# Elementwise-weighted attention, gated scan and top-two mixture-of-experts layer

A Trainium2 kernel in raw Bass, and a series of changes to it. Each change is traced through the code, then its result is given.

The kernel handles four units of tokens, each with eight attention steps, a normalization, a gated scan, a second normalization and a top-two choice of experts. TensorE, the vector engine and the scalar engine walk a schedule of beats: `BEAT` places a unit's steps, and `FFN_RATES` places the pieces of the expert iterations. Unit 0 is sent densely through all sixteen experts, with its inputs multiplied into `weighed`, while units 1 to 3 are scattered by gpsimd into blocks of slots, run as routed groups and gathered back for `combine`. TensorE writes PSUM banks such as `ring`, `acc`, `side` and `turn`, the vector and scalar engines evacuate them, and sync issues most loads and the output stores. Counting semaphores such as `hid_done`, `act_done`, `res_read` and `stored` order the engines and protect the rotating buffers.

## The inputs

The reference program's inputs, by name, type and shape:

~~~text
x: float32 [4, 1, 1024, 64]
L0_tok_d_gamma_batched: float32 [1024, 1024]
L0_tok_Wq: float32 [64, 64]
L0_tok_bq: float32 [64]
L0_tok_Wk: float32 [64, 64]
L0_tok_bk: float32 [64]
L0_tok_Wv: float32 [64, 64]
L0_tok_bv: float32 [64]
L0_tok_Wo: float32 [64, 64]
L0_tok_bo: float32 [64]
L0_tok_prelu_a: float32 []
L0_attn_Wx: float32 [64, 128]
L0_attn_bx: float32 [128]
L0_attn_Wbc: float32 [64, 256]
L0_attn_bbc: float32 [256]
L0_attn_Wd: float32 [64, 128]
L0_attn_bd: float32 [128]
L0_attn_Wy: float32 [128, 64]
L0_attn_by: float32 [64]
L0_ffn_gate_w: float32 [64, 16]
L0_ffn_gate_b: float32 [16]
L0_ffn_w1: float32 [16, 64, 128]
L0_ffn_w2: float32 [16, 64, 128]
L0_ffn_w3: float32 [16, 128, 64]
~~~

## The kernel

This version passes the check below. Parts that the changes do not touch are left out, as marked.

~~~python
from contextlib import ExitStack
import concourse.bass as bass
from concourse import mybir
F32 = mybir.dt.float32
BF16 = mybir.dt.bfloat16
I32 = mybir.dt.int32
ALU = mybir.AluOpType
ACT = mybir.ActivationFunctionType
AX_X = mybir.AxisListType.X
PE_ENGINE = mybir.EngineType.PE
SP_ENGINE = mybir.EngineType.SP
P = 128
NB, T, D = 4, 1024, 64
CH = 128
NE, HID = 16, 128
HALVES, UNITS = 2, 4
LAST = UNITS - 1
BH = NB // HALVES
CW = T // 2
JT = T // P
UT = BH * CW // P
TT = UT // BH
STEPS = JT
ALL_STEPS = UNITS * STEPS
DENSE_UNIT = 0
PARTS = UNITS - 1
GB = 4
PAIRS = GB // 2
OWN = NE
OWN_GROUPS = OWN // GB
SHARED = 2 * UT
GROUPS = (OWN + SHARED) // GB
ROUTED = PARTS * GROUPS
def part_of(u):
    return u - 1
def part_and_group(n):
    return divmod(n, GROUPS)
SHARED_NO = {n: i for i, n in enumerate(n for n in range(ROUTED) if part_and_group(n)[1] >= OWN_GROUPS)}
SHARED_AT = {i: n for n, i in SHARED_NO.items()}
DENSE = 2 * NE
ALL_GROUPS = ROUTED + DENSE
EPS = 1e-5
LAST_TILES = 4
COMBINES = UT // LAST_TILES
D0, X0, B0, C0, SSMCOLS = 0, 128, 256, 384, 512
BK, BQ, BX, BB, BC, BD, PRELU, BO, BY, NVEC = 0, 1, 2, 3, 4, 5, 6, 7, 8, 9
NEG_A, NEG_BO, HALF_BD, NDER = 0, 1, 2, 3
VW, VB, VO, VCOLS = 0, 128, 256, 320
BEAT = {
    "relu": (1, 1), "sq1": (4, 4), "std1": (4, 4), "tanh_table": (0, 10), "turned": (6, 6), "tanh": (11, 8),
    "keep": (12, 8), "half": (22, 22), "sqrt_table": (11, 15), "sq2": (18, 17), "std2": (19, 17), "h": (21, 18),
    "center1": (3, 1), "turn": (6, 7), "d": (7, 7), "x": (8, 8), "b": (10, 10), "c": (12, 12), "out": (15, 14),
    "center2": (16, 16), "turn_h": (21, 17), "count": (24, 22), "owner_row": (31, 23), "prelu": (1, 0),
    "var1": (3, 0), "scale1": (5, 0), "xs": (9, 8), "bx": (13, 10), "scan0": (13, 12), "scan1": (13, 13),
    "read": (13, 13), "residual": (14, 14), "var2": (19, 17), "scale2": (19, 17), "logits": (19, 17),
    "mark0": (21, 17), "one0": (21, 17), "mark1": (23, 19), "one1": (23, 21), "place": (24, 22), "slots": (25, 23),
    "spread": (29, 23), "owners": (32, 27), "weights": (24, 36), "dispatch": (25, 0), "x_turn": (23, 2),
    "x_taken": (27, 2), "given_turn0": (26, 2), "given_taken0": (28, 4), "given_turn1": (28, 2),
    "given_taken1": (29, 2),
}
ROUTING = ("count", "owner_row", "place", "slots", "spread", "owners")
DENSE_WORK = ("dispatch", "x_turn", "x_taken", "given_turn0", "given_taken0", "given_turn1", "given_taken1")
MIX_LAG = 1
MIX_BUFS = 3
PV_LAG = 3
UB = 2 * STEPS
BEATS = UNITS * UB - 2 + PV_LAG + max(last for _, last in BEAT.values()) + 1
PROJ1_BEATS = {5: "V", 7: "K0", 8: "Q0", 9: "K1", 10: "Q1"}
GATE_W_BEAT = 12
SLOT_BUFS = 4
ACT_BUFS = 4
RES_LAG = 3
WEIGHTS_AFTER = (-1, -1, -1, -1, 3, 3, 5, 7, 9, 10, 11, 15)
FFN_BEAT = 66
FFN_RATES = (2, 2, 0, 1, 2, 2, 5, 3, 4, 4, 1, 5, 4, 2, 5, 3, 2, 3, 5, 4, 3, 5, 4, 2)
POOL_ORDER = ("n0", "n1", "s1", "n2", "s2", "n3", "s3", "g1", "g2", "g3")
PIECES = 4
WEIGHT_BUFS = 8
RES_BUFS = 4
GIVEN_LOADS = 4
DENSE_RUNS = (12, 0, 0, 20)
FIRST_TURN = 23
def items():
    order, e = [], 0
    for r, n in enumerate(DENSE_RUNS):
        order += [("dense", k) for k in range(e, e + n)]
        e += n
        if r < PARTS:
            order += [("routed", g) for g in range(r * GROUPS, (r + 1) * GROUPS)]
    return order
ITEMS = items()
ROUTED_POS = [ITEMS.index(("routed", g)) for g in range(ROUTED)]
DENSE_POS = [ITEMS.index(("dense", k)) for k in range(DENSE)]
COMBINE_AFTER = (35, 37, 39, 43, 49, 58)
WARM = 50
WARM2 = 20
def unit_end(u):
    return UB * (u + 1) - 2 + PV_LAG
def due(name, m):
    units = range(1, UNITS) if name in ROUTING else (DENSE_UNIT,) if name in DENSE_WORK else range(UNITS)
    return [u for u in units if m - unit_end(u) == BEAT[name][u == LAST]]
def scores_at(m):
    step = m // 2 if m % 4 == 2 else (m + 1) // 2
    return [step] if m % 4 in (2, 3) and 0 < step < ALL_STEPS else []
def pv_at(m):
    step = 2 * (m // 4 - 1) + m % 4
    return [step] if m % 4 < 2 and 0 <= step < ALL_STEPS else []
def expert_pieces_at(m):
    k = m - FFN_BEAT
    if not 0 <= k < len(FFN_RATES):
        return []
    first = sum(FFN_RATES[:k])
    return [divmod(i, PIECES) for i in range(first, first + FFN_RATES[k])]
def result_iteration(p):
    kind, k = ITEMS[p]
    return p + RES_LAG + (kind == "dense" and k % 2 == 0)
def results_at(n):
    return [p for p in range(ALL_GROUPS) if result_iteration(p) == n]
END_AT = tuple(result_iteration(DENSE_POS[(c + 1) * NE - 1]) for c in range(2))
TURN_AT = (max(END_AT[0] + 1, FIRST_TURN), END_AT[1])
ADD_AT = (TURN_AT[0] + 1, TURN_AT[1])
EARLY_PIECES = sum(len(expert_pieces_at(m)) for m in range(BEATS))
def out_order():
    order = []
    routed = [(u, m) for u in range(1, UNITS) for m in range(COMBINES)]
    for n in range(ALL_GROUPS + RES_LAG + 1):
        order += [part for part, at in zip(routed, COMBINE_AFTER) if at == n]
        if n in ADD_AT:
            order.append((DENSE_UNIT, ADD_AT.index(n)))
    return order
OUT_ORDER = out_order()
def build_layer(nc, xT, dgT, wqk, vecs, wssm, wgate, rows, wvo, wy, w12, w3, out):
    with ExitStack() as ctx:
        def sb(name, shape, dt=F32):
            return ctx.enter_context(nc.sbuf_tensor(name, shape, dt))
        def sem(name):
            return ctx.enter_context(nc.semaphore(name))
        slots_dram = [nc.dram_tensor(f"slots{r}", [GROUPS * GB * P, D], F32).ap() for r in range(PARTS)]
        given_dram = nc.dram_tensor("given", [BH, NE, CW], F32).ap()
        results_dram = [nc.dram_tensor(f"results{r}", [GROUPS * GB * P, D], F32).ap() for r in range(PARTS)]
# ... lines 141 to 213 left out
        ring = ctx.enter_context(nc.psum_tensor("ring", [P, 4, CW], F32))
        acc = ctx.enter_context(nc.psum_tensor("acc", [P, CW], F32))
        side = ctx.enter_context(nc.psum_tensor("side", [P, 2, CW], F32))
        turn = ctx.enter_context(nc.psum_tensor("turn", [P, CW], F32))
# ... lines 218 to 261 left out
        def unit_of(u):
            return u // 2, u % 2
        def load_of_dg(th, j):
            return ld_dg[4 * th + j // 2]
        def rows_b(b):
            return slice(b * D, (b + 1) * D)
        def result_bank(n):
            return turn[:, 0:GB * D]
        sum_bank = acc[:, 0:CW // 2]
        slots_bank = side[:, 0, 0:PAIRS * P]
        def turned_sum(c):
            return side[:, 1, 0:GB * D]
        def count_bank(u):
            return (side[:, 1] if u == LAST else turn)[:, 0:(UT + 1) * NE]
        def owner_bank(u):
            return (side[0:1, 1] if u == LAST else turn[0:1])[:, CW - SHARED:CW]
        def own_expert(block):
            return NE - 1 - block
        def hidden_banks(n):
            return ring[:, 2 * (n % 2):2 * (n % 2) + 2, :]
        def tiles(bank):
            return bank.rearrange("p (i d) -> p i d", d=D)
        KQ_ORDER = ("K0", "Q0", "K1", "Q1")
        def kq_bank(hh, name):
            if hh == 0:
                return side[:, 0 if name[0] == "K" else 1, :]
            return {"K0": turn[:, :], "Q0": side[:, 0, :], "K1": side[:, 1, :], "Q1": turn[:, :]}[name]
        def v_bank(hh, c):
            return (turn[:, :], acc[:, :])[c] if hh == 0 else side[:, c, :]
        def kq_part(hh, name):
            c = int(name[1])
            return kq[:, hh, 0 if name[0] == "K" else 1, c * CW:(c + 1) * CW]
        @block.sync
        def _(sp):
            def load_x(hh, c):
                sp.dma_start(xs[:, hh, c * CW:(c + 1) * CW],
                             xT[hh * BH:(hh + 1) * BH, :, c * CW:(c + 1) * CW].rearrange("b d t -> (b d) t")
                             ).then_inc(ld_x[hh][c], 16)
            def load_dg(th, jj):
                sp.dma_start(dg[:, th, 2 * jj:2 * jj + 2, :],
                             dgT[2 * jj * P:(2 * jj + 2) * P, th * CW:(th + 1) * CW]
                             .rearrange("(a p) t -> p a t", p=P)).then_inc(ld_dg[4 * th + jj], 16)
            sp.dma_start(wqk_sb[:, :], wqk).then_inc(ld_wqk, 16)
            load_x(0, 0)
            sp.dma_start(wvo_sb, wvo).then_inc(ld_wvo, 16)
            sp.dma_start(vec[:, :], vecs).then_inc(ld_vec, 16)
            load_dg(0, 0)
            load_x(0, 1)
# ... lines 310 to 312 left out
            load_x(1, 1)
            sp.dma_start(wgate_sb[:, :], wgate).then_inc(ld_small, 16)
            sp.dma_start(wssm_sb[:, :], wssm).then_inc(ld_small, 16)
            sp.dma_start(row[:, :], rows).then_inc(ld_small, 16)
            sp.dma_start(wy_sb[:, :], wy).then_inc(ld_small, 16)
            for jj in range(4):
                load_dg(1, jj)
            sp.wait_ge(consts, 1)
            for r in range(PARTS):
                flat = slots_dram[r].rearrange("(p z c) e -> p z (c e)", p=P, c=256 // D)
                sp.dma_start(flat, zeros[:, :].unsqueeze(1).broadcast_to([P, flat.shape[1], 256])).then_inc(zeroed, 16)
            for r in (0, D):
                sp.dma_start(w12_sb[r:r + D, :, :], w12.rearrange("(e d) c -> d e c", d=D)).then_inc(ld_w12, 16)
            sp.dma_start(w3_sb[:, :], w3).then_inc(ld_w3, 16)
            def store_given():
                sp.wait_ge(given_done, BH)
                for b in range(BH):
                    sp.dma_start(given_dram[b], given_t[:, b, :]).then_inc(given_stored, 16)
            def spread_given(i):
                sp.wait_ge(mixed_done, ALL_STEPS - STEPS if i < GIVEN_LOADS // 2 else ALL_STEPS)
                e = slice(i * NE // GIVEN_LOADS, (i + 1) * NE // GIVEN_LOADS)
                for b in range(BH):
                    sp.dma_start(weighed[rows_b(b), e, :],
                                 given_dram[b, e, :].unsqueeze(0).broadcast_to([D, NE // GIVEN_LOADS, CW])).then_inc(ld_given[i], 16)
            def load_slots(n):
                r, g = part_and_group(n)
                if g == 0:
                    sp.wait_ge(scattered[r], 16 * 2 * UT)
                if n >= SLOT_BUFS:
                    sp.wait_ge(sturned, n - SLOT_BUFS + 1)
                sp.dma_start(slots[:, n % SLOT_BUFS, :, :],
                             slots_dram[r][g * GB * P:(g + 1) * GB * P, :]
                             .rearrange("(n p) c -> p n c", p=P)).then_inc(ld_slots[n % SLOT_BUFS], 16)
            def load_weights(k):
                r, g = part_and_group(SHARED_AT[k])
                if g == OWN_GROUPS:
                    sp.wait_ge(owner_done, r + 1)
                _, owner = nc.values_load_multi_w_load_instructions(
                    owner_i[0:1, k * GB:(k + 1) * GB], engines=[SP_ENGINE], min_val=0, max_val=NE - 1,
                    skip_runtime_bounds_check_because="the owner of a block is at most NE - 1")
                if k >= WEIGHT_BUFS:
                    sp.wait_ge(hid_done, ROUTED_POS[SHARED_AT[k - WEIGHT_BUFS]] + 1)
                for j in range(GB):
                    sp.dma_start(w12_shared[rows_b(j % 2), k % WEIGHT_BUFS, j // 2, :],
                                 w12[bass.ds(owner[j] * D, D), :]).then_inc(ld_shared[k % WEIGHT_BUFS], 16)
            store_given()
            sp.wait_ge(given_stored, 16 * BH)
            for i in range(GIVEN_LOADS // 2):
                spread_given(i)
            for k in range(len(SHARED_NO)):
                if WEIGHTS_AFTER[k] < 0:
                    load_weights(k)
            for i in range(GIVEN_LOADS // 2, GIVEN_LOADS):
                spread_given(i)
            for n in range(ROUTED):
                load_slots(n)
                for k in range(len(SHARED_NO)):
                    if WEIGHTS_AFTER[k] == n:
                        load_weights(k)
            def out_tiles(u, i0, n_tiles, b):
                hh, c = unit_of(u)
                t0, nt = c * TT + i0 // BH, n_tiles // BH
                sp.dma_start(
                    out[hh * BH + b, t0 * P:(t0 + nt) * P, :].rearrange("(t p) d -> p t d", p=P),
                    h[:, u, i0:i0 + n_tiles, :].rearrange("p (t b) d -> p t b d", b=BH)[:, :, b, :]).then_inc(out_done, 16)
            done = 0
            for u, m in OUT_ORDER:
                if u == DENSE_UNIT:
                    sp.wait_ge(summed, m + 1)
                else:
                    done += 1
                    sp.wait_ge(combined, done)
                for b in range(BH):
                    out_tiles(u, m * LAST_TILES, LAST_TILES, b)
            sp.wait_ge(out_done, 16 * BH * len(OUT_ORDER))
        @block.gpsimd
        def _(pool):
            n = [0]
            def link(ins):
                n[0] += 1
                ins.then_inc(consts_pool, 1)
                pool.wait_ge(consts_pool, n[0])
            link(pool.memset(ones_f[:, :], 1.0))
            link(pool.memset(ones[:, :], 1.0))
# ... lines 397 to 413 left out
            link(pool.iota(iota_i[:, :], [[P, NE]], 0, P))
            pool.tensor_copy(block_at[:, :], iota_i[0:SHARED, :]).then_inc(consts, 1)
            def scale_rows(u):
                pool.wait_ge(raw_taken, u + 1)
                pool.wait_ge(scale_done, u + 1)
                pool.tensor_tensor(n2[:, u % 2], n2[:, u % 2], stats[:, 1, 2, :].unsqueeze(2).broadcast_to([P, UT, D]),
                                   ALU.mult).then_inc(norm_done[1], 1)
            def scatter(u):
                r = part_of(u)
                pool.wait_ge(zeroed, 16 * PARTS)
                pool.wait_ge(norm_done[1], u + 1)
                pool.wait_ge(slot_done, r + 1)
                for i in range(UT):
                    for k in range(2):
                        pool.indirect_dma_start(
                            out=slots_dram[r], out_offset=bass.IndirectOffsetOnAxis(ap=slot_i[:, r, k, i:i + 1], axis=0),
                            in_=n2[:, u % 2, i, :], in_offset=None).then_inc(scattered[r], 16)
            def gather(u):
                r = part_of(u)
                for i in range(RES_BUFS):
                    pool.wait_ge(stored[i], 16 * ((r + 1) * GROUPS // RES_BUFS))
                for i in range(UT):
                    for k in range(2):
                        pool.indirect_dma_start(
                            out=back_v[:, r, i, k, :], out_offset=None, in_=results_dram[r],
                            in_offset=bass.IndirectOffsetOnAxis(ap=slot_i[:, r, k, i:i + 1], axis=0)
                        ).then_inc(gathered[r * COMBINES + i // LAST_TILES], 16)
            for name in POOL_ORDER:
                u = int(name[1])
                if name[0] == "n":
                    scale_rows(u)
                elif name[0] == "s":
                    scatter(u)
                else:
                    gather(u)
        @block.scalar
        def _(s):
            def take_kq(hh, name):
                n = 4 * hh + KQ_ORDER.index(name)
                s.wait_ge(kq_proj, n + 1)
                col = BK if name[0] == "K" else BQ
                s.activation(kq_part(hh, name), kq_bank(hh, name), ACT.Identity, bias=vec[:, col:col + 1]).then_inc(kq_done, 1)
            def relus(u):
                s.wait_ge(pv_done, (u + 1) * STEPS)
                if u >= 1:
                    s.wait_ge(c_done, u)
                if u >= 2:
                    s.wait_ge(h2_done, u - 1)
                s.activation(hT[:, u % 2, :], acc[:, :], ACT.Relu, bias=vec[:, BO:BO + 1]).then_inc(relu_done, 1)
                s.activation(relu_neg[:, :], acc[:, :], ACT.Relu, scale=-1.0, bias=der[:, NEG_BO:NEG_BO + 1]).then_inc(relu_done, 1)
# ... lines 464 to 478 left out
            def take_raw(u):
                s.wait_ge(cen_done[1], u + 1)
                if u == 2:
                    s.wait_ge(x_turned, 1)
                if u > 2:
                    s.wait_ge(scattered[part_of(u - 2)], 16 * 2 * UT)
                s.activation(n2[:, u % 2].rearrange("p i d -> p (i d)"), side[:, 1, :], ACT.Copy).then_inc(raw_taken, 1)
            def norm_std(which, u):
                s.wait_ge(var_done[which], u + 1)
                s.activation(stats[:, which, 1, :], stats[:, which, 0, :], ACT.Sqrt, scale=1.0 / D,
                             bias=eps[:, 0:1]).then_inc(std_done[which], 1)
            def load_table(u, n, func):
                s.activation(spare[:, 4 * u + n:4 * u + n + 1], eps[:, :], func)
            def take_turned(u):
                s.wait_ge(turned, u + 1)
                s.activation(nT[:, :], turn[:, :], ACT.Copy).then_inc(nT_done, 1)
            def take_d(u):
                s.wait_ge(d_done, u + 1)
                if u >= 1:
                    s.wait_ge(wy_done, u)
                    s.wait_ge(scan_done, 2 * u)
                s.activation(tnh[:, :, :], side[:, :, :], ACT.Tanh, scale=0.5, bias=der[:, HALF_BD:HALF_BD + 1]).then_inc(tanh_done, 1)
                s.wait_ge(tanh_done, u + 1)
                s.activation(drive[:, :, :], tnh[:, :, :], ACT.Copy, scale=0.5, bias=0.5).then_inc(sig_done, 1)
            def take_keep(u):
                s.activation(keep[:, :, :], tnh[:, :, :], ACT.Copy, scale=-0.5, bias=0.5).then_inc(keep_done, 1)
            def take_h(u):
                s.wait_ge(h2_done, u + 1)
                s.activation(h[:, u].rearrange("p i d -> p (i d)"), side[:, 1, :], ACT.Copy).then_inc(h_done, 1)
            def take_x(u):
                s.wait_ge(x_turned, 1)
                s.activation(nT2[:, :], turn[:, :], ACT.Copy).then_inc(nT2_done, 1)
            def take_given(b):
                s.wait_ge(given_turned, b + 1)
                s.activation(given_t[:, b, :], turn[0:NE, :], ACT.Copy).then_inc(given_done, 1)
            def take_sum(c):
                s.wait_ge(res_done, DENSE_POS[(c + 1) * NE - 1] + 1)
                s.activation(sum_t[:, c, :], sum_bank, ACT.Copy).then_inc(sum_done, 1)
            def half_tanhs(u):
                s.wait_ge(diff_done, u + 1)
                s.activation(half_tanh[:, u], diff[:, u], ACT.Tanh, scale=0.5).then_inc(half_done, 1)
            def take_slots(n):
                s.wait_ge(sturned, n + 1)
                if n >= 2:
                    s.wait_ge(hid_done, ROUTED_POS[n - 2] + 1)
                s.activation(slots_t[:, n % 2].rearrange("p n c -> p (n c)"), slots_bank, ACT.Copy).then_inc(sin_done, 1)
            def silus(n):
                s.wait_ge(hid_done, n + 1)
                if n >= 2:
                    s.wait_ge(act_done, n - 1)
                s.activation(silu[:, n % 2], hidden_banks(n)[:, :, 0:PAIRS * P], ACT.Silu).then_inc(silu_done, 1)
            def take_result(n):
                s.wait_ge(res_done, ROUTED_POS[n] + 1)
                if n >= RES_BUFS:
                    s.wait_ge(stored[n % RES_BUFS], 16 * (n // RES_BUFS))
                s.activation(res[:, n % RES_BUFS].rearrange("p n d -> p (n d)"), result_bank(n), ACT.Copy).then_inc(res_read, 1)
                r, g = part_and_group(n)
                s.wait_ge(res_read, n + 1)
                s.dma_start(results_dram[r][g * GB * P:(g + 1) * GB * P, :]
                            .rearrange("(n p) d -> p n d", p=P), res[:, n % RES_BUFS]).then_inc(stored[n % RES_BUFS], 16)
            def expert_piece(n, piece):
                if piece == 0 and n < ALL_GROUPS and ITEMS[n][0] == "routed":
                    take_slots(ITEMS[n][1])
                if piece == 2 and 1 <= n <= ALL_GROUPS:
                    silus(n - 1)
                if piece == 3:
                    for p in results_at(n):
                        if ITEMS[p][0] == "routed":
                            take_result(ITEMS[p][1])
                if piece == 3 and n in END_AT:
                    take_sum(END_AT.index(n))
            s.wait_ge(consts_pool, 1)
            s.activation(spare[:, 0:1], ones_f[:, :], ACT.Tanh)
            s.wait_ge(ld_vec, 16)
            s.wait_ge(der_done, 1)
# ... lines 554 to 596 left out
        def _(pe):
            def warm_up(n):
                for i in range(n):
                    pe.matmul(ring[:, 0, 0:P], ones[:, :], ones[:, :], start=True, stop=True)
            def project_kq(hh, name):
# ... lines 602 to 604 left out
                if hh == 0 and c == 1:
                    pe.wait_ge(kq_done, 1 if name == "K1" else 2)
                if hh == 1 and name == "K0":
                    pe.wait_ge(v_done, 1)
# ... lines 609 to 616 left out
            def project_v(hh, c):
                pe.wait_ge(wv_done, 2 if c == 0 else 3)
                if hh == 1:
                    pe.wait_ge(kq_done, 4)
                pe.wait_ge(ld_x[hh][c], 16)
                for j in range(JT // 2):
                    x0 = c * CW + j * P
                    mm = pe.matmul(v_bank(hh, c)[:, j * P:(j + 1) * P], xs[:, hh, x0:x0 + P], wv[:, :], start=True, stop=True)
                mm.then_inc(v_proj, 1)
# ... lines 626 to 642 left out
            def pv(step):
# ... lines 644 to 654 left out
                mm.then_inc(pv_done, 1)
            def center1(u):
                pe.wait_ge(prelu_done, u + 1)
                if u == 0:
# ... lines 659 to 670 left out
            def turn_norm(u):
                pe.wait_ge(norm_done[0], u + 1)
                rows_ = n1[:, :, :].rearrange("p (t b) d -> p t (b d)", b=BH)
                for t in range(TT):
                    mm = pe.transpose(turn[:, t * P:(t + 1) * P], rows_[:, t, :], ident[:, :])
                mm.then_inc(turned, 1)
            def product(col, done):
                for b in range(BH):
                    mm = pe.matmul(side[:, b, :], wssm_sb[rows_b(b), col:col + CH], nT[rows_b(b), :], start=True, stop=True)
                mm.then_inc(done, 1)
            def product_d(u):
                pe.wait_ge(nT_done, u + 1)
                if u == 0:
                    pe.wait_ge(ld_small, 64)
                    pe.wait_ge(kq_done, 8)
                    pe.wait_ge(gate_w_done, 1)
                else:
                    pe.wait_ge(logits_done, u)
                    pe.wait_ge(h_done, u)
                product(D0, d_done)
            def product_x(u):
                pe.wait_ge(tanh_done, u + 1)
                product(X0, x_done)
            def product_b(u):
                pe.wait_ge(xs_done, u + 1)
                product(B0, b_done)
            def product_c(u):
                pe.wait_ge(bx_done, u + 1)
                product(C0, c_done)
            def ssm_out(u):
                pe.wait_ge(read_done, u + 1)
                for b in range(BH):
                    mm = pe.matmul(side[rows_b(b), 0, :], wy_sb[:, :], read[:, b, :], start=True, stop=True)
                mm.then_inc(wy_done, 1)
            def center2(u):
                pe.wait_ge(hT2_done, u + 1)
                for t in range(TT):
# ... lines 708 to 713 left out
                mm.then_inc(raw_done, 1)
            def turn_h(u):
                pe.wait_ge(raw_taken, u + 1)
                for t in range(TT):
                    mm = pe.transpose(side[:, 1, t * P:(t + 1) * P], hT[:, u % 2, t * P:(t + 1) * P], ident[:, :])
                mm.then_inc(h2_done, 1)
            def count(u):
                r = part_of(u)
                pe.wait_ge(chosen_done, r + 1)
# ... lines 723 to 735 left out
            def owner_rows(u):
                r = part_of(u)
                pe.wait_ge(spread_done, r + 1)
                pe.wait_ge(count_read, r + 1)
                pe.matmul(owner_bank(u), owner_col[0:SHARED, :], ident[0:SHARED, 0:SHARED],
                          start=True, stop=True).then_inc(owner_row, 1)
            owner = {}
            def turn_slots(n):
# ... lines 744 to 752 left out
            def turn_x(u):
                pe.wait_ge(norm_done[1], u + 1)
                pe.wait_ge(nT_done, u + 2)
                rows_ = n2[:, u % 2].rearrange("p (t b) d -> p t (b d)", b=BH)
                for t in range(TT):
                    mm = pe.transpose(turn[:, t * P:(t + 1) * P], rows_[:, t, :], ident[:, :])
                mm.then_inc(x_turned, 1)
            def hidden(p, q):
# ... lines 761 to 763 left out
                if g >= OWN_GROUPS and q == 0:
                    if g == OWN_GROUPS:
                        pe.wait_ge(owner_done, r + 1)
                    _, owner[n] = nc.values_load_multi_w_load_instructions(
                        owner_i[0:1, k * GB:(k + 1) * GB], engines=[PE_ENGINE], min_val=0, max_val=NE - 1,
                        skip_runtime_bounds_check_because="the owner of a block is at most NE - 1")
                    pe.wait_ge(ld_shared[k % WEIGHT_BUFS], 16 * GB * (k // WEIGHT_BUFS + 1))
                pe.wait_ge(sin_done, n + 1)
                if p >= 2:
# ... lines 773 to 784 left out
            def result(p):
# ... lines 786 to 791 left out
                else:
                    pe.wait_ge(res_read, n)
                pe.wait_ge(act_done, p + 1)
                for k in range(GB):
# ... lines 796 to 800 left out
            def turn_given(b):
                pe.wait_ge(dispatch_done, 1)
                if b == 0:
                    pe.wait_ge(nT2_done, 1)
                else:
                    pe.wait_ge(given_done, b)
                for t in range(TT):
                    mm = pe.transpose(turn[0:NE, t * P:(t + 1) * P], dispatch[:, 0, t * BH + b, :], ident[:, :])
                mm.then_inc(given_turned, 1)
            def hidden_dense(p):
                c, e = divmod(ITEMS[p][1], NE)
                if p == 0:
                    pe.wait_ge(ld_w12, 32)
                    pe.wait_ge(mixed_done, ALL_STEPS)
                if c == 0:
                    pe.wait_ge(weighed_done, e + 1)
                if p >= 2:
                    pe.wait_ge(act_done, p - 1)
                cols = slice(c * PAIRS * P, (c + 1) * PAIRS * P)
                for part in range(2):
                    for b in range(BH):
                        x = weighed[rows_b(b), e, cols] if part else nT2[rows_b(b), cols]
                        mm = pe.matmul(hidden_banks(p)[:, b, part * PAIRS * P:(part + 1) * PAIRS * P],
                                       w12_sb[rows_b(b), e, part * HID:(part + 1) * HID], x, start=True, stop=True)
                mm.then_inc(hid_done, 1)
            def result_dense(p):
                c, e = divmod(ITEMS[p][1], NE)
                if c == 0 and e == 0:
                    pe.wait_ge(ld_w3, 16)
                    pe.wait_ge(relu_done, 2 * UNITS)
                if c == 1 and e == 0:
# ... lines 832 to 837 left out
            def turn_sum(c):
# ... lines 839 to 847 left out
                mm.then_inc(sum_turned, 1)
            def expert_piece(n, piece):
                if piece == 0 and n < ALL_GROUPS and ITEMS[n][0] == "routed":
                    turn_slots(ITEMS[n][1])
                if piece == 1 and 1 <= n <= ALL_GROUPS:
                    if ITEMS[n - 1][0] == "routed":
                        for q in range(PAIRS):
                            hidden(n - 1, q)
                    else:
                        hidden_dense(n - 1)
                if piece == 2:
                    for p in results_at(n):
                        (result if ITEMS[p][0] == "routed" else result_dense)(p)
                if piece == 3 and n in TURN_AT:
                    turn_sum(TURN_AT.index(n))
# ... lines 863 to 923 left out
        def _(dve):
            steps = [0]
            def link(ins):
                steps[0] += 1
                ins.then_inc(dve_step, 1)
                dve.wait_ge(dve_step, steps[0])
            def row_of(r, n):
                return r[:, :].unsqueeze(1).broadcast_to([P, n, r.shape[1]])
            def take_v(hh, c):
                dve.wait_ge(v_proj, 2 * hh + c + 1)
                dve.tensor_tensor(v[:, hh, c * JT // 2:(c + 1) * JT // 2].rearrange("p j b d -> p (j b) d"),
                                  tiles(v_bank(hh, c)), row_of(row_v, JT), ALU.add).then_inc(v_done, 1)
            def mix(step):
                u, j = divmod(step, STEPS)
                if u < 2 and j % 2 == 0:
                    dve.wait_ge(load_of_dg(u, j), 16)
                dve.wait_ge(scores_done, step + 1)
                if step >= MIX_BUFS:
                    dve.wait_ge(pv_done, step - MIX_BUFS + 1)
                r = 2 * (step % 2)
                dve.tensor_tensor(mixed[:, step % MIX_BUFS], ring[:, r:r + 2, :],
                                  dg[:, u % 2, j, :].unsqueeze(1).broadcast_to([P, BH, CW]), ALU.mult).then_inc(mixed_done, 1)
            def prelu(u):
                dve.wait_ge(relu_done, 2 * u + 2)
                dve.scalar_tensor_tensor(out=hT[:, u % 2, :], in0=relu_neg[:, :], scalar=der[:, NEG_A:NEG_A + 1],
                                         in1=hT[:, u % 2, :], op0=ALU.mult, op1=ALU.add).then_inc(prelu_done, 1)
            def norm_var(which, u):
                dve.wait_ge(squared[which], 1)
                dve.tensor_reduce(stats[:, which, 0, :], squares[:, :, :], AX_X, ALU.add).then_inc(var_done[which], 1)
            def norm_scale(which, u):
# ... lines 954 to 960 left out
                if u >= 1:
                    dve.wait_ge(turned, u)
                dve.tensor_tensor(n1[:, :, :], tiles(turn[:, :]), stats[:, 0, 2, :].unsqueeze(2).broadcast_to([P, UT, D]),
                                  ALU.mult).then_inc(norm_done[0], 1)
            def ssm_xs(u):
                dve.wait_ge(x_done, u + 1)
                dve.wait_ge(sig_done, u + 1)
                dve.scalar_tensor_tensor(out=drive[:, :, :], in0=side[:, :, :], scalar=vec[:, BX:BX + 1], in1=drive[:, :, :],
                                         op0=ALU.add, op1=ALU.mult).then_inc(xs_done, 1)
            def ssm_bx(u):
                dve.wait_ge(b_done, u + 1)
                dve.wait_ge(xs_done, u + 1)
                dve.scalar_tensor_tensor(out=drive[:, :, :], in0=side[:, :, :], scalar=vec[:, BB:BB + 1], in1=drive[:, :, :],
                                         op0=ALU.add, op1=ALU.mult).then_inc(bx_done, 1)
            def ssm_scan(u, b):
                dve.wait_ge(bx_done, u + 1)
                dve.wait_ge(keep_done, u + 1)
                if u >= 2:
                    dve.wait_ge(read_done, u - 1)
                start = 0.0 if u % 2 == 0 else state[:, b, 0, CW - 1:CW]
                dve.tensor_tensor_scan(state[:, b, u % 2, :], keep[:, b, :], drive[:, b, :], start,
                                       ALU.mult, ALU.add).then_inc(scan_done, 1)
            def ssm_read(u):
                dve.wait_ge(c_done, u + 1)
                dve.wait_ge(scan_done, 2 * u + 2)
                dve.scalar_tensor_tensor(out=read[:, :, :], in0=side[:, :, :], scalar=vec[:, BC:BC + 1],
                                         in1=state[:, :, u % 2, :], op0=ALU.add, op1=ALU.mult).then_inc(read_done, 1)
            def residual(u):
                dve.wait_ge(wy_done, u + 1)
                dve.scalar_tensor_tensor(out=hT[:, u % 2, :], in0=side[:, 0, :], scalar=vec[:, BY:BY + 1], in1=hT[:, u % 2, :],
                                         op0=ALU.add, op1=ALU.add).then_inc(hT2_done, 1)
            def take_logits(u):
                dve.wait_ge(raw_done, u + 1)
                dve.wait_ge(scale_done, u + 1)
                raw = side[:, 0, 0:UT * NE].rearrange("p (i e) -> p i e", e=NE)
                link(dve.tensor_tensor(logits[:, :, :], raw, stats[:, 1, 2, :].unsqueeze(2).broadcast_to([P, UT, NE]), ALU.mult))
                dve.tensor_tensor(logits[:, :, :], logits[:, :, :], row_of(row, UT), ALU.add).then_inc(logits_done, 1)
            full = [P, UT, NE]
            def choose_marks(u, k):
                if k == 0:
                    dve.wait_ge(logits_done, u + 1)
                link(dve.tensor_reduce(best[:, k], logits[:, :, :], AX_X, ALU.max))
                link(dve.tensor_tensor(mark[:, :, :], logits[:, :, :], best[:, k].unsqueeze(2).broadcast_to(full), ALU.is_equal))
                link(dve.tensor_tensor(mark[:, :, :], mark[:, :, :], rank_of[:, :].unsqueeze(1).broadcast_to(full), ALU.mult))
            def choose_one(u, k):
# ... lines 1006 to 1015 left out
                dve.tensor_tensor(diff[:, u], best[:, 0], best[:, 1], ALU.subtract).then_inc(diff_done, 1)
            def place(u):
                n = UT * NE
                dve.wait_ge(count_done, part_of(u) + 1)
# ... lines 1020 to 1027 left out
            def give_slots(u):
                r = part_of(u)
                dve.wait_ge(count_read, r + 1)
                link(dve.tensor_tensor(found[:, :, :, :], top[:, :, :, :],
                                       slot[:, :, :].unsqueeze(1).broadcast_to([P, 2, UT, NE]), ALU.mult))
                link(dve.tensor_reduce(slot_f[:, :, :], found[:, :, :, :], AX_X, ALU.add))
                dve.scalar_tensor_tensor(out=slot_i[:, r], in0=r_b[:, :, :], scalar=float(P), in1=slot_f[:, :, :],
                                         op0=ALU.mult, op1=ALU.add).then_inc(slot_done, 1)
            def spread(u):
                r = part_of(u)
                link(dve.tensor_tensor(is_past[:, :], first_slot[0:SHARED, :], block_at[:, :], ALU.is_le))
                if r >= 1:
                    dve.wait_ge(owner_row, r)
                dve.tensor_reduce(owner_col[:, :], is_past[:, :], AX_X, ALU.add).then_inc(spread_done, 1)
            def owners(u):
                r = part_of(u)
                dve.wait_ge(owner_row, r + 1)
                of_part = owner_i[:, r * SHARED:(r + 1) * SHARED]
                link(dve.tensor_scalar(of_part, owner_bank(u), -1.0, None, ALU.add))
                dve.tensor_scalar(of_part, of_part, NE - 1, None, ALU.bitwise_and).then_inc(owner_done, 1)
            def weights(u):
                dve.wait_ge(half_done, u + 1)
                for k in range(2):
                    link(dve.tensor_scalar(weight[:, u, :, k], half_tanh[:, u], 0.5 - k, 0.5, ALU.mult, ALU.add))
            def gated(n):
                dve.wait_ge(silu_done, n + 1)
                if n >= ACT_BUFS:
                    dve.wait_ge(res_done, n - ACT_BUFS + 1)
                dve.tensor_tensor(act[:, n % ACT_BUFS], hidden_banks(n)[:, :, PAIRS * P:2 * PAIRS * P], silu[:, n % 2],
                                  ALU.mult).then_inc(act_done, 1)
            def dispatches(u):
                for k in range(2):
                    link(dve.tensor_tensor(dispatch[:, k], top[:, k], weight[:, u, :, k].unsqueeze(2).broadcast_to(full), ALU.mult))
                dve.tensor_tensor(dispatch[:, 0], dispatch[:, 0], dispatch[:, 1], ALU.add).then_inc(dispatch_done, 1)
            def weigh(e):
                dve.wait_ge(ld_given[e // (NE // GIVEN_LOADS)], 16 * BH)
                dve.wait_ge(nT2_done, 1)
                dve.tensor_tensor(weighed[:, e, :], weighed[:, e, :], nT2[:, :], ALU.mult).then_inc(weighed_done, 1)
            def add_sum(c):
                i = slice(c * GB, (c + 1) * GB)
                dve.wait_ge(sum_turned, c + 1)
                dve.wait_ge(h_done, DENSE_UNIT + 1)
                dve.tensor_tensor(h[:, DENSE_UNIT, i], h[:, DENSE_UNIT, i], tiles(turned_sum(c)), ALU.add).then_inc(summed, 1)
            def expert_piece(n, piece):
                if piece == 3 and 1 <= n <= ALL_GROUPS:
                    gated(n - 1)
                if piece == 3:
                    for e in range(NE):
                        if n == max(DENSE_POS[e] - 1, 0):
                            weigh(e)
                if piece == 2:
                    for i, at in enumerate(COMBINE_AFTER):
                        if at == n:
                            combine(*divmod(i, COMBINES))
                if piece == 3 and n in ADD_AT:
                    add_sum(ADD_AT.index(n))
            def combine(r, m):
                u = r + 1
                i = slice(m * LAST_TILES, (m + 1) * LAST_TILES)
                dve.wait_ge(gathered[r * COMBINES + m], 16 * 2 * LAST_TILES)
                dve.wait_ge(h_done, u + 1)
                got = back_v[:, r, i]
                link(dve.tensor_tensor(got, got, weight[:, u, i, :].unsqueeze(3).broadcast_to([P, LAST_TILES, 2, D]), ALU.mult))
                link(dve.tensor_tensor(h[:, u, i], h[:, u, i], got[:, :, 0, :], ALU.add))
                dve.tensor_tensor(h[:, u, i], h[:, u, i], got[:, :, 1, :], ALU.add).then_inc(combined, 1)
            dve.wait_ge(ld_vec, 16)
            link(dve.tensor_scalar(der[:, NEG_A:NEG_BO + 1], vec[:, PRELU:BO + 1], -1.0, None, ALU.mult))
            dve.tensor_scalar(der[:, HALF_BD:HALF_BD + 1], vec[:, BD:BD + 1], 0.5, None, ALU.mult).then_inc(der_done, 1)
            dve.wait_ge(der_done, 1)
            dve.wait_ge(wvo_done, 1)
# ... lines 1098 to 1158 left out
def kernel(**inputs):
# ... lines 1160 to 1162 left out
    def a(name):
        return np.asarray(inputs[name])
    def both(m):
        return np.concatenate([m, m], axis=0)
    def diagonal(m):
        z = np.zeros_like(m)
        return np.concatenate([np.concatenate([m, z], axis=1), np.concatenate([z, m], axis=1)], axis=0)
# ... lines 1170 to 1188 left out
    args = [nc.dram_tensor(k, m.shape, mybir.dt.from_np(m.dtype), kind="ExternalInput").ap() for k, m in arrays.items()]
    out = nc.dram_tensor("out", (NB, T, D), F32, kind="ExternalOutput").ap()
# ... lines 1191 to 1194 left out
~~~

## The check

Each version is built for the chip and then run in the instruction-level simulator with its race detector on. The run must end, and the outputs must be finite and agree with the reference within bounds. A version can fail by a data race (a PSUM bank conflict among them), a semaphore race, a deadlock, NaN or inf, wrong values, a read of memory that it has not written, or a refusal by the build. The simulator fills memory that was never written with NaN and refuses most reads of bytes that still belong to an earlier tile.

## Change 1, to the kernel above

~~~diff
--- before.py
+++ after.py
@@ -70,16 +70,16 @@
 SLOT_BUFS = 4
 ACT_BUFS = 4
 RES_LAG = 3
-WEIGHTS_AFTER = (-1, -1, -1, -1, 3, 3, 5, 7, 9, 10, 11, 15)
+STORE_LAG = 6
 FFN_BEAT = 66
-FFN_RATES = (2, 2, 0, 1, 2, 2, 5, 3, 4, 4, 1, 5, 4, 2, 5, 3, 2, 3, 5, 4, 3, 5, 4, 2)
-POOL_ORDER = ("n0", "n1", "s1", "n2", "s2", "n3", "s3", "g1", "g2", "g3")
+FFN_RATES = (2, 2, 0, 1, 2, 2, 5, 4, 3, 4, 1, 4, 3, 2, 4, 4, 2, 4, 3, 4, 4, 4, 6, 1)
+POOL_ORDER = ("n0", "n1", "w0", "w1", "s1", "n2", "w2", "w3", "s2", "n3", "s3", "g1", "g2", "g3")
 PIECES = 4
 WEIGHT_BUFS = 8
 RES_BUFS = 4
 GIVEN_LOADS = 4
-DENSE_RUNS = (12, 0, 0, 20)
-FIRST_TURN = 23
+DENSE_RUNS = (16, 0, 2, 14)
+FIRST_TURN = 30
 def items():
     order, e = [], 0
     for r, n in enumerate(DENSE_RUNS):
@@ -91,7 +91,7 @@
 ITEMS = items()
 ROUTED_POS = [ITEMS.index(("routed", g)) for g in range(ROUTED)]
 DENSE_POS = [ITEMS.index(("dense", k)) for k in range(DENSE)]
-COMBINE_AFTER = (35, 37, 39, 43, 49, 58)
+COMBINE_AFTER = (32, 34, 47, 49, 55, 56)
 WARM = 50
 WARM2 = 20
 def unit_end(u):
@@ -355,20 +355,33 @@
                 for j in range(GB):
                     sp.dma_start(w12_shared[rows_b(j % 2), k % WEIGHT_BUFS, j // 2, :],
                                  w12[bass.ds(owner[j] * D, D), :]).then_inc(ld_shared[k % WEIGHT_BUFS], 16)
+            def store_results(n):
+                r, g = part_and_group(n)
+                sp.wait_ge(res_read, n + 1)
+                sp.dma_start(results_dram[r][g * GB * P:(g + 1) * GB * P, :]
+                             .rearrange("(n p) d -> p n d", p=P), res[:, n % RES_BUFS]).then_inc(stored[n % RES_BUFS], 16)
             store_given()
             sp.wait_ge(given_stored, 16 * BH)
             for i in range(GIVEN_LOADS // 2):
                 spread_given(i)
-            for k in range(len(SHARED_NO)):
-                if WEIGHTS_AFTER[k] < 0:
-                    load_weights(k)
-            for i in range(GIVEN_LOADS // 2, GIVEN_LOADS):
-                spread_given(i)
+            n_stored = 0
             for n in range(ROUTED):
+                r, g = part_and_group(n)
+                if g == 0:
+                    for i in range(GROUPS - OWN_GROUPS):
+                        load_weights(SHARED_NO[n + OWN_GROUPS + i])
+                    if r == 0:
+                        for i in range(GIVEN_LOADS // 2, GIVEN_LOADS):
+                            spread_given(i)
+                behind = STORE_LAG
+                if g == 0:
+                    behind = 1 if DENSE_RUNS[r] > RES_LAG else RES_LAG + 1
+                while n_stored <= n - behind:
+                    store_results(n_stored)
+                    n_stored += 1
                 load_slots(n)
-                for k in range(len(SHARED_NO)):
-                    if WEIGHTS_AFTER[k] == n:
-                        load_weights(k)
+            for n in range(n_stored, ROUTED):
+                store_results(n)
             def out_tiles(u, i0, n_tiles, b):
                 hh, c = unit_of(u)
                 t0, nt = c * TT + i0 // BH, n_tiles // BH
@@ -438,10 +451,18 @@
                             out=back_v[:, r, i, k, :], out_offset=None, in_=results_dram[r],
                             in_offset=bass.IndirectOffsetOnAxis(ap=slot_i[:, r, k, i:i + 1], axis=0)
                         ).then_inc(gathered[r * COMBINES + i // LAST_TILES], 16)
+            def weigh(i):
+                pool.wait_ge(ld_given[i], 16 * BH)
+                pool.wait_ge(nT2_done, 1)
+                e = slice(i * NE // GIVEN_LOADS, (i + 1) * NE // GIVEN_LOADS)
+                pool.tensor_tensor(weighed[:, e, :], weighed[:, e, :],
+                                   nT2[:, :].unsqueeze(1).broadcast_to([P, NE // GIVEN_LOADS, CW]), ALU.mult).then_inc(weighed_done, 1)
             for name in POOL_ORDER:
                 u = int(name[1])
                 if name[0] == "n":
                     scale_rows(u)
+                elif name[0] == "w":
+                    weigh(u)
                 elif name[0] == "s":
                     scatter(u)
                 else:
@@ -532,10 +553,6 @@
                 if n >= RES_BUFS:
                     s.wait_ge(stored[n % RES_BUFS], 16 * (n // RES_BUFS))
                 s.activation(res[:, n % RES_BUFS].rearrange("p n d -> p (n d)"), result_bank(n), ACT.Copy).then_inc(res_read, 1)
-                r, g = part_and_group(n)
-                s.wait_ge(res_read, n + 1)
-                s.dma_start(results_dram[r][g * GB * P:(g + 1) * GB * P, :]
-                            .rearrange("(n p) d -> p n d", p=P), res[:, n % RES_BUFS]).then_inc(stored[n % RES_BUFS], 16)
             def expert_piece(n, piece):
                 if piece == 0 and n < ALL_GROUPS and ITEMS[n][0] == "routed":
                     take_slots(ITEMS[n][1])
@@ -813,7 +830,7 @@
                     pe.wait_ge(ld_w12, 32)
                     pe.wait_ge(mixed_done, ALL_STEPS)
                 if c == 0:
-                    pe.wait_ge(weighed_done, e + 1)
+                    pe.wait_ge(weighed_done, e // (NE // GIVEN_LOADS) + 1)
                 if p >= 2:
                     pe.wait_ge(act_done, p - 1)
                 cols = slice(c * PAIRS * P, (c + 1) * PAIRS * P)
@@ -1059,10 +1076,6 @@
                 for k in range(2):
                     link(dve.tensor_tensor(dispatch[:, k], top[:, k], weight[:, u, :, k].unsqueeze(2).broadcast_to(full), ALU.mult))
                 dve.tensor_tensor(dispatch[:, 0], dispatch[:, 0], dispatch[:, 1], ALU.add).then_inc(dispatch_done, 1)
-            def weigh(e):
-                dve.wait_ge(ld_given[e // (NE // GIVEN_LOADS)], 16 * BH)
-                dve.wait_ge(nT2_done, 1)
-                dve.tensor_tensor(weighed[:, e, :], weighed[:, e, :], nT2[:, :], ALU.mult).then_inc(weighed_done, 1)
             def add_sum(c):
                 i = slice(c * GB, (c + 1) * GB)
                 dve.wait_ge(sum_turned, c + 1)
@@ -1071,10 +1084,6 @@
             def expert_piece(n, piece):
                 if piece == 3 and 1 <= n <= ALL_GROUPS:
                     gated(n - 1)
-                if piece == 3:
-                    for e in range(NE):
-                        if n == max(DENSE_POS[e] - 1, 0):
-                            weigh(e)
                 if piece == 2:
                     for i, at in enumerate(COMBINE_AFTER):
                         if at == n:
~~~

The change moves result stores from the scalar queue to sync, multiplies weighed on gpsimd in four batches, and reorders weight loads, dense runs and combines. Two things are to be checked: whether store_results, load_weights and load_slots in sync's order never wait on work that needs a later sync item, and whether hidden_dense's weighed_done threshold covers the batch holding expert e.

`store_results(n)` waits for `take_result(n)`, issued three iterations after the group's position, so the three items behind it need their slots. `STORE_LAG = 6` has result n - 6 stored by `load_slots(n)`, when slots through n - 1 are loaded. At n == 8 and n == 16 `behind` is 4: results through 4 and 12 are stored, needing slots through 7 and 15. `load_slots(n)` waits for `sturned` at n - 3, an earlier load's work. At n == 8 `load_weights` needs `owners(2)`, beat 81, by which 43 pieces are issued: iterations 0 to 10, all dense. At n == 16 it needs `owners(3)`, beat 92, by which 71 pieces are issued and slots through 1 used, and `hid_done` at 24, using slots through 8. The first `combine`, at 32, needs results 0 to 7, stored ahead of `load_slots(13)`. Results 15 and 23, for the combines at 47 and 55, are taken at iterations 34 and 44. Every wait points back.

Gpsimd's `weigh(i)` multiplies experts 4i to 4i + 3 and adds 1. `POOL_ORDER` keeps w0 to w3 in sequence, and the Trainium skill's TensorE page gives GPSIMD strict order per core, so count i + 1 covers batches 0 to i. Expert e lies in batch e // 4, whose count e // 4 + 1 is exactly the threshold; c == 1 items follow expert 15's wait for 4.

Verdict: it passes the check.

Result: the version passed the check.

## Change 2, to the kernel above

~~~diff
--- before.py
+++ after.py
@@ -813,7 +813,7 @@
                     pe.wait_ge(ld_w12, 32)
                     pe.wait_ge(mixed_done, ALL_STEPS)
                 if c == 0:
-                    pe.wait_ge(weighed_done, e + 1)
+                    pe.wait_ge(weighed_done, e // (NE // GIVEN_LOADS) + 1)
                 if p >= 2:
                     pe.wait_ge(act_done, p - 1)
                 cols = slice(c * PAIRS * P, (c + 1) * PAIRS * P)
~~~

The change makes hidden_dense wait for weighed_done at e // (NE // GIVEN_LOADS) + 1 instead of e + 1. Two things are to be checked: whether every remaining wait ahead of the c == 1 matmuls still covers their reads of weighed, and whether that count of weighed_done implies weighed[:, e, :] has been multiplied before the c == 0 matmuls read it.

`hidden_dense` has no `weighed_done` wait when c == 1. Its first such item sits at position 40 and waits for `act_done` at 39, so `gated(38)` has finished. The vector queue issues that at n == 39, after `weigh(15)` at n == `max(DENSE_POS[e] - 1, 0)` == 38. VectorE's queue is strict first-in, first-out, as the Trainium skill's PSUM page states, so all sixteen products precede those reads.

For c == 0, the vector engine's `weigh(e)` multiplies one expert and adds 1, so `weighed[:, e, :]` is finished only at count e + 1. `NE // GIVEN_LOADS` is 4, so expert 2 waits for 2 // 4 + 1 == 1, which `weigh(0)` alone supplies. Its other wait, `pe.wait_ge(act_done, p - 1)`, asks for 1, which `gated(0)` supplies. At n == 1, piece 3, the vector queue issues `gated(0)` and only then `weigh(2)`.

Both counts are therefore reached with `weigh(2)` still outstanding. The matmuls with `part` == 1 read `weighed[rows_b(b), e, cols]` at e == 2 unordered against that write, so TensorE can take unmultiplied values.

Verdict: it fails with a data race.

Result: the version failed with a data race.

~~~text
RaceCondition: Single-core race (core 0)
READ(dg) without proper synchronization with prior op WRITE(dg) which is DVE instruction #136, but this READ is only synchronized with DVE instructions through #135.
Prior Instruction I-3663 : DVE TensorTensor wait:S[nT2_done]>=1 out=[dt.float32@dg_set+1024:[[8192, 128], [1, 512]]] in=[dt.float32@dg_set+1024:[[8192, 128], [1, 512]], dt.float32@nT2_set:[[512, 128], [1, 512]]] op=AluOpType.mult  update:S[weighed_done]++1
Current Instruction I-2057 :  PE Matmult out=[dt.float32@ring_set+256:[[2048, 128], [1, 256]]] in=[dt.float32@dg_set+1024:[[8192, 64], [1, 256]], dt.float32@w12_sb_set+640:[[4096, 64], [1, 128]]] start_tensor_calc=True stop_tensor_calc=True tile_size=(64, 128) tile_position=(0, 0) 
~~~

## Change 3, on top of change 1

This one passes the check and is taken as given; later changes start from it.

~~~diff
--- before.py
+++ after.py
@@ -47,16 +47,16 @@
 NEG_A, NEG_BO, HALF_BD, NDER = 0, 1, 2, 3
 VW, VB, VO, VCOLS = 0, 128, 256, 320
 BEAT = {
-    "relu": (1, 1), "sq1": (4, 4), "std1": (4, 4), "tanh_table": (0, 10), "turned": (6, 6), "tanh": (11, 8),
-    "keep": (12, 8), "half": (22, 22), "sqrt_table": (11, 15), "sq2": (18, 17), "std2": (19, 17), "h": (21, 18),
-    "center1": (3, 1), "turn": (6, 7), "d": (7, 7), "x": (8, 8), "b": (10, 10), "c": (12, 12), "out": (15, 14),
-    "center2": (16, 16), "turn_h": (21, 17), "count": (24, 22), "owner_row": (31, 23), "prelu": (1, 0),
-    "var1": (3, 0), "scale1": (5, 0), "xs": (9, 8), "bx": (13, 10), "scan0": (13, 12), "scan1": (13, 13),
-    "read": (13, 13), "residual": (14, 14), "var2": (19, 17), "scale2": (19, 17), "logits": (19, 17),
-    "mark0": (21, 17), "one0": (21, 17), "mark1": (23, 19), "one1": (23, 21), "place": (24, 22), "slots": (25, 23),
-    "spread": (29, 23), "owners": (32, 27), "weights": (24, 36), "dispatch": (25, 0), "x_turn": (23, 2),
-    "x_taken": (27, 2), "given_turn0": (26, 2), "given_taken0": (28, 4), "given_turn1": (28, 2),
-    "given_taken1": (29, 2),
+    "relu": (0, 0), "sq1": (1, 4), "std1": (2, 5), "tanh_table": (2, 8), "turned": (6, 6), "tanh": (9, 7),
+    "keep": (11, 7), "half": (24, 19), "sqrt_table": (15, 14), "sq2": (17, 14), "std2": (18, 15), "h": (22, 16),
+    "center1": (2, 3), "turn": (6, 6), "d": (7, 7), "x": (9, 8), "b": (9, 9), "c": (13, 10), "out": (15, 13),
+    "center2": (16, 14), "turn_h": (22, 15), "count": (25, 19), "owner_row": (32, 21), "prelu": (0, 2),
+    "var1": (5, 2), "scale1": (5, 2), "xs": (9, 8), "bx": (11, 9), "scan0": (13, 9), "scan1": (13, 9),
+    "read": (13, 10), "residual": (14, 13), "var2": (18, 15), "scale2": (20, 15), "logits": (21, 15),
+    "mark0": (22, 16), "one0": (23, 16), "mark1": (23, 17), "one1": (23, 18), "place": (25, 19), "slots": (27, 20),
+    "spread": (30, 20), "owners": (32, 21), "weights": (25, 24), "dispatch": (25, 0), "x_turn": (26, 0),
+    "x_taken": (26, 0), "given_turn0": (28, 0), "given_taken0": (28, 0), "given_turn1": (30, 0),
+    "given_taken1": (30, 0),
 }
 ROUTING = ("count", "owner_row", "place", "slots", "spread", "owners")
 DENSE_WORK = ("dispatch", "x_turn", "x_taken", "given_turn0", "given_taken0", "given_turn1", "given_taken1")
~~~

## Change 4, on top of change 3

~~~diff
--- before.py
+++ after.py
@@ -78,8 +78,8 @@
 WEIGHT_BUFS = 8
 RES_BUFS = 4
 GIVEN_LOADS = 4
-DENSE_RUNS = (16, 0, 2, 14)
-FIRST_TURN = 30
+DENSE_RUNS = (12, 0, 0, 20)
+FIRST_TURN = 23
 def items():
     order, e = [], 0
     for r, n in enumerate(DENSE_RUNS):
@@ -91,7 +91,7 @@
 ITEMS = items()
 ROUTED_POS = [ITEMS.index(("routed", g)) for g in range(ROUTED)]
 DENSE_POS = [ITEMS.index(("dense", k)) for k in range(DENSE)]
-COMBINE_AFTER = (32, 34, 47, 49, 55, 56)
+COMBINE_AFTER = (35, 37, 39, 43, 49, 58)
 WARM = 50
 WARM2 = 20
 def unit_end(u):
~~~

The change sets DENSE_RUNS to (12, 0, 0, 20), FIRST_TURN to 23 and COMBINE_AFTER to (35, 37, 39, 43, 49, 58). Two things are to be checked: whether turn_slots writes slots_bank only after the last unit's reads of that side bank, and whether store_results and gather can complete each part before the vector queue blocks in its combine.

`slots_bank` lies in `side[:, 0]`, which the last unit's `residual` and then `take_logits(3)` read, the latter at beat 65 + 15 == 80. With twelve dense items first, `turn_slots(0)` is piece 48, at beat 83. Three pieces earlier on that queue `hidden_dense(10)` waits for `act_done` at 9, given by `gated(8)` in piece 39, beat 81. VectorE is strict first-in, first-out (the Trainium skill's PSUM page), so this count covers the logits read.

Routed group n now sits at position 12 + n, and its result is taken at iteration 15 + n. `gather(1)` needs results 0 to 7: the last is taken at iteration 22 and stored ahead of `load_slots(13)`, while `combine(0, 0)` comes at 35. Result 15 is taken at 30, against 39 for `combine(1, 0)`; result 23 at 38, against 49 for `combine(2, 0)`.

Sync is not held up on the way. At n == 8 and n == 16 it stores through 4 and 12, needing slots through 7 and 15, already loaded. Its `owner_done` waits for 2 and 3 are met by `owners(2)` and `owners(3)` at beats 81 and 86, by which only iterations 0 to 14 are issued, using slots through 2. Its `hid_done` wait for 20 needs slots through 8, loaded at n == 8.

Verdict: it passes the check.

Result: the version passed the check.
